# A change to a kernel

A Trainium2 kernel in raw Bass. Each change is traced through the code before it is run; then its result is given, and at the end why.

## The inputs

From the reference program:

~~~python
kernel_name = 'mk_prb_d1_jaxref_r8_3a9162'
~~~

The reference program's inputs, by name, type and shape:

~~~text
L0_attn_x: float32 [8, 512, 128]
L0_attn_norm_w: float32 [128]
L0_attn_in_proj_w: float32 [512, 128]
L0_attn_conv_w: float32 [256, 1, 4]
L0_attn_conv_b: float32 [256]
L0_attn_x_proj_w: float32 [40, 256]
L0_attn_dt_proj_w: float32 [256, 8]
L0_attn_dt_proj_b: float32 [256]
L0_attn_A_log: float32 [256, 16]
L0_attn_D_param: float32 [256]
L0_attn_out_proj_w: float32 [128, 256]
L0_ffn_w_router: float32 [8, 128]
L0_ffn_w_gate: float32 [8, 128, 352]
L0_ffn_w_up: float32 [8, 128, 352]
L0_ffn_w_down: float32 [8, 352, 128]
~~~

## The kernel

This version passes the check below. Parts that the changes do not touch are left out, as marked.

~~~python
import numpy as np
import concourse.bass as bass
from concourse import mybir
from contextlib import ExitStack
FP32 = mybir.dt.float32
FP16 = mybir.dt.float16
ALU = mybir.AluOpType
ACT = mybir.ActivationFunctionType
AX = mybir.AxisListType
def build(nc, x, norm_w, w_in, conv_w, conv_b, x_proj, dt_proj, dt_b, a_log, d_par, w_out,
          w_router, w_gu, w_dn, ident, rank8, before, tri, lanes, lanes16, xn_rows, y_slots, b_rows, out):
    P = 128
    NB, T, H = 8, 512, 128
    HW = H + 2
    TT = T // P
    NT = NB * TT
    NH = 2
    C = NH * P
    S = 16
    K = conv_w.shape[0]
    R = dt_proj.shape[0]
    E, F = w_gu.shape[0], w_gu.shape[2] // 2
    NF = 3
    FS = F // NF
    FW = F - (NF - 1) * FS
    FN = [FS] * (NF - 1) + [FW]
    NJ = 72
    assert NJ * P >= 2 * NT * P + E * (P - 1)
    CH = 4
    NXS = 5
    NW = 4
# ... lines 32 to 40 left out
    with ctx:
# ... lines 42 to 45 left out
        id_sb = sb("id_sb", [P, P])
# ... lines 47 to 77 left out
        which = sb("which", [P, NJ])
# ... lines 79 to 110 left out
        bct_full = sb("bct_full", [P, T])
        bct = bct_full[0:2 * S + R, :]
# ... lines 113 to 115 left out
        bc_sb = [sb(f"bc_sb{i}", [P, TT, 2 * S]) for i in range(2)]
# ... lines 117 to 124 left out
        h_sb = [sb(f"h_sb{i}", [P, NH, T]) for i in range(2)]
# ... lines 126 to 128 left out
        b_ring = [xn_all[:, :, :].rearrange("p n h -> p (n h)")[:, i * CH * T:(i + 1) * CH * T].rearrange("p (s t) -> p s t", t=T)
                  for i in range(2)]
        c_ring = [xh_all[:, :, :].rearrange("p n h -> p (n h)")[:, i * CH * T:(i + 1) * CH * T].rearrange("p (s t) -> p s t", t=T)
# ... lines 132 to 152 left out
        assert NH * C == T and K == TT
        bank = [ctx.enter_context(nc.psum_tensor(f"bank{i}", [P, 512], FP32)) for i in range(8)]
        DBU = bank[0:2]
        XD = bank[5]
        HT = [bank[2 + q][:, :].rearrange("p (a c) -> p a c", a=2) for q in range(2)]
        YB = bank[2:4]
        FB = bank[4:6]
        GB, UB = bank[6], bank[7]
        DAB2, DAB3 = (bank[0], bank[1]), (bank[0], bank[1], bank[5])
        XHB, LGB, MAP = bank[6], bank[7], bank[6]
        z_bank = lambda b: FB[0] if b else UB
        names = """in_taps in_first in_late in_rest sp_relu sp_one c_own0 c_own1 c_own2 c_own3 in_x0 in_x1 in_x2 in_x3 w_in0 w_in1 w_in2 w_in3 w_scaled ones rk_mm xs_in0 xs_in1
                   xs_in2 xs_in3 xs_in4 wt_set which_rdy wt_rdy xn_o0 xn_o1 xt_mm xt_rdy th_rdy ga_rdy hid_rdy dn_mm ys_rdy ys_out0 ys_out1 first0
# ... lines 166 to 172 stand in the diff
        def wait(eng, name, val):
            if val > 0:
                eng.wait_ge(s[name], val)
        SLOTS = [(1, k) for k in range(4, S)] + [(b, k) for b in (2, 3, 4) for k in range(S)] + [(5, k) for k in range(12)]
        assert len(SLOTS) == NJ
        TILE = {b * S + k: j for j, (b, k) in enumerate(SLOTS)}
        def tile(g):
            return TILE.get(g)
# ... lines 181 to 183 left out
        LATE_ROWS = {1: (24, 28), 4: (28, 32)}
        def b_turn(k):
            return {0: 4, 1: 5, 3: 6, 5: 7}.get(k)
        BY_PE = [k for k in range(1, S)] + [6 * S + k for k in (3, 5, 6, 7, 8, 9, 10, 11, 12, 13, 14, 15)] + [7 * S + k for k in range(2, S)]
        BY_POOL = [n for n in range(S, NB * S) if n not in BY_PE]
        IN_SBUF = [0] + BY_PE[:-(S - 2)] + [7 * S + 1] + BY_PE[-(S - 2):]
        def turned_before(n):
# ... lines 191 to 196 stand in the diff
        ADDED = [(b, c) for b in SUMMED for c in range(2)] + [(3, 0), (4, 0), (3, 1), (4, 1)]
        EACH = {5: [0] * 14 + [1, 2],
                6: [1, 2, 2, 1, 2, 2, 2, 2, 2, 2, 2, 2, 2, 2, 2, 1],
                7: [2, 2, 3, 2, 2, 3, 2, 2, 3, 2, 3, 2, 2, 2, 0, 0]}
        SUM_AT = {6 * S + 7: [(5, 0)], 6 * S + 9: [(5, 1)], 6 * S + 12: [(0, 0)], 6 * S + 13: [(0, 1)], 6 * S + 14: [(1, 0), (1, 1)],
                  7 * S + 6: [(2, 0)], 7 * S + 7: [(2, 1)], 7 * S + 8: [(6, 0)], 7 * S + 9: [(6, 1)]}
        COMBINE_AT = {6 * S + 14: 0, 6 * S + 15: 1, 7 * S + 8: 2}
        ADD_AT, n0 = {}, 0
        for b0, counts in EACH.items():
            for k0, n in enumerate(counts):
# ... lines 207 to 213 stand in the diff
        SKIP_AT, CONV0, TANH0, UNIT0 = 9, (6, 7), 8, 9
        PROJECT_AT = {b: 11 if b > 5 else 10 for b in range(1, NB)}
        COLS_AT = {5: 14, 6: 14}
        RAISE_AT, CORRECT_AT = ([{b: at[b == 6] for b in range(1, NB - 1)} for at in (((4, 5), (5, 7)), ((7, 8), (9, 10)))])
        DELTA_AT, SCALE_AT = ([{b: at[b == 6] for b in range(1, NB - 1)} for at in (((10, 11), (11, 12)), ((12, 13), (12, 13)))])
        def z_step(b):
            return {13: 1, 15: 0} if b == 0 else {7: 1, 11: 0} if b == 6 else {4: 1, 6: 0}
        def z_turn(b, k):
            return list(z_step(b)).index(k)
        def bank_of(b, m):
            return DAB2[m % 2] if 0 < b < 6 else DAB3[m % 3]
        def freed(b, m):
            if 0 < b < 6:
                return 2 * S * b + m - 1
            if m >= 3:
                return 2 * S * b + m - 2
            return 0 if b == 0 else 2 * S * (b - 1) + (2 * S - 1, 2 * S, 2 * S - 2 if b == 7 else 0)[m]
# ... lines 231 to 239 left out
        def _(sp):
            for i, (n0, n1) in enumerate(XP):
                if i == 1:
                    sp.wait_ge(s["in_first"], FIRST)
                sp.dma_start(x_sb[:, n0:n1, :], x_v[:, n0:n1, :]).then_inc(s[f"in_x{i}"], 16)
            for dst, src_of in ((dtw_sb, dt_proj), (wr_sb[:, :], w_router), (xp_sb[:, :, :], x_proj),
                                (a_sb[:, :, :], a_log), (rank_sb[:, :], rank8), (before_sb[:, :], before), (tri_sb[:, :, :], tri),
                                (lanes_sb[:, :], lanes), (lanes16_sb[:, :], lanes16), (d_sb[:, :], d_par), (wo_sb[:, :, :], w_out)):
                sp.dma_start(dst, src_of).then_inc(s["in_rest"], 16)
            def rows_kept(i):
                sp.wait_ge(s["xn_w"], (i + 1) * NT // 2)
                sp.wait_ge(s["wt_set"], 2)
                n = NT // 2
                sp.dma_start(xn_rows[bass.ds(i * n * P, n * P), :].rearrange("(n p) h -> p n h", p=P),
                             xn_all[:, i * n:(i + 1) * n, :]).then_inc(s[f"xn_o{i}"], 16)
            def store(j):
                wait(sp, "ys_rdy", j + 1)
                sp.dma_start(y_slots[bass.ds(j * P, P), :], ys[j % 2][:, :]).then_inc(s[f"ys_out{j % 2}"], 16)
            def weights(j):
                wait(sp, "dn_mm", j - NW + 1)
                i = j % NW
                e = sp.value_load(texp[0:1, bass.ds(j, 1)], min_val=0, max_val=E - 1)
                sp.dma_start(wgu_sb[i][:, :], w_gu[bass.ds(e, 1), :, :].rearrange("a p f -> p (a f)")).then_inc(s[f"w_in{i}"], 16)
                sp.dma_start(wd_sb[i][:, :, :].rearrange("p c h -> p (c h)"),
                             w_dn[bass.ds(e, 1), :, :].rearrange("a p f -> p (a f)")).then_inc(s[f"w_in{i}"], 16)
            sp.wait_ge(s["ones"], 1)
            def rows_out(b):
                sp.wait_ge(s["bct_rdy"], b + 1)
                sp.dma_start(b_rows[bass.ds(b * 2 * S, 2 * S), :], bct_full[0:2 * S, :]).then_inc(s["b_st"], 16)
            def rows_in(b, c):
                if c == 0:
                    sp.wait_ge(s["b_st"], 16 * (b + 1))
                m = (b - 1) * (S // CH) + c
                wait(sp, "dbu_p", pooled_before(S + CH * (m - 1)))
                sp.dma_start(b_ring[c % 2], b_rows[bass.ds(b * 2 * S + c * CH, CH), :].rearrange("(a s) t -> a (s t)", a=1).to_broadcast([P, CH * T])).then_inc(s[f"b_in{c % 2}"], 16)
            def spread_rows(dst, row, n):
# ... lines 276 to 282 stand in the diff
                    sp.wait_ge(s["b_st"], 16)
                    sp.wait_ge(s["w_scaled"], 5)
                spread_rows(own[i].rearrange("p s t -> p (s t)"), S + 2 * i, 2).then_inc(s[f"c_own{i}"], 16)
            def step(b, k):
                if k in (1, 4, 8):
                    out_rows_in(b, 1 + k // 4)
# ... lines 289 to 309 left out
            sp.wait_ge(s["xh_pe"], 4)
            out_rows_in(0, 2)
            rows_out(1)
            sp.wait_ge(s["xh_pe"], NB)
# ... lines 314 to 316 left out
            sp.wait_ge(s["acc_w"], NB)
            sp.wait_ge(s["xn_o0"], 16)
            rows_in(1, 0)
            sp.wait_ge(s["xn_o1"], 16)
            rows_in(1, 1)
            out_rows_in(1, 0)
            sp.wait_ge(s["texp_rdy"], 1)
# ... lines 324 to 328 left out
            for b in (5, 0, 1, 2, 6, 3, 4):
                if b in (5, 6):
                    sp.wait_ge(s["o_rdy"], b + 1)
                elif b in SUMMED:
                    sp.wait_ge(s["comb"], b + 1)
                else:
                    sp.wait_ge(s[f"both{b}"], 16 * TT)
                sp.dma_start(out_v[:, b * TT:(b + 1) * TT, :], acc[:, b * TT:(b + 1) * TT, :]).then_inc(s["o_out"], 16)
            for i in range(2):
                wait(sp, "o_rdy", NB + i)
                n = (NB - 1) * TT + 2 * i
                sp.dma_start(out_v[:, n:n + 2, :], acc[:, n:n + 2, :]).then_inc(s["o_out"], 16)
            sp.wait_ge(s["o_out"], 16 * (NB + 1))
        def raise_sum(eng, ops, b, hf):
            eng.wait_ge(s["sp_exp"], 2 * b + hf + 1)
            ops.tensor_tensor(sp_m[:, hf, :], sp_m[:, hf, :], sp_y[:, hf, :], ALU.add).then_inc(s["sp_sum"], 1)
        def correct(eng, ops, b, hf):
            eng.wait_ge(s["sp_corr"], b)
            eng.wait_ge(s["sp_sum"], 2 * b + hf + 1)
            ops.tensor_tensor(sp_m[:, hf, :], sp_m[:, hf, :], sp_e[:, hf, :], ALU.subtract).then_inc(s["sp_rem"], 1)
        def remainder(eng, ops, b, halves=(0, 1)):
            for hf in halves:
                raise_sum(eng, ops, b, hf)
            for hf in halves:
                correct(eng, ops, b, hf)
        def softplus(eng, ops, b, q, halves=(0, 1)):
            eng.wait_ge(s["sp_ln"], b + 2)
            wait(eng, "da_rdy", 2 * S * (b - 1))
            if b == 1:
                eng.wait_ge(s["p_rdy"], 8)
            for hf in halves:
                eng.wait_ge(s["sp_rem"], 2 * b + hf + 1)
                ops.tensor_tensor(delta[q][:, hf, :], sp_d[:, hf, :], sp_m[:, hf, :], ALU.add).then_inc(s["delta_rdy"], 1)
        def input_scale(eng, ops, b, q, halves=(0, 1)):
            if b == 2:
                eng.wait_ge(s["dut_mm"], 2)
            for hf in halves:
                eng.wait_ge(s["delta_rdy"], 2 * b + hf + 1)
                ops.tensor_tensor(du[q][:, hf, :], delta[q][:, hf, :], u_sb[b % 3][:, hf, :], ALU.mult).then_inc(s["du_rdy"], 1)
        @block.scalar
        def _(act):
            for dst, src_of in ((win_sb[:, :], w_in), (nw_sb[:, :], norm_w), (id_sb[:, :], ident)):
# ... lines 371 to 376 left out
            def xh_out(b):
                act.wait_ge(s["xh_pe"], b + 1)
                nc.scalar.activation(xhT[:, b, K - 1:], XHB[:, :], ACT.Copy).then_inc(s["xhT_c"], 1)
            def totals_out():
                act.wait_ge(s["tot_mm"], 1)
                nc.scalar.activation(totc[:, :], LGB[:, 0:2], ACT.Copy).then_inc(s["tot_out"], 1)
            def ranks_out():
                act.wait_ge(s["rk_mm"], 1)
                nc.scalar.activation(wgu_sb[2][:, 0:NT * E + E], LGB[:, 0:NT * E + E], ACT.Copy).then_inc(s["rk_out"], 1)
# ... lines 386 to 388 left out
            root(ST_ROOT, slice(0, TT))
            xh_out(0)
            def decay(n):
                b, k = n // S, n % S
                i = IN_SBUF.index(n)
                for hf in range(NH):
                    if i >= ND:
                        act.wait_ge(s["h_rdy"], 2 * IN_SBUF[i - ND] + hf + 1)
                    if k == 0:
                        act.wait_ge(s["delta_rdy"], 2 * b + hf + 1)
                    nc.scalar.activation(da_of(n)[:, hf, :], delta[b % 2][:, hf, :], ACT.Exp,
                                         scale=a_sb[:, hf, k:k + 1]).then_inc(s["da_rdy"], 1)
# ... lines 401 to 407 stand in the diff
                    act.wait_ge(s["delta_rdy"], 2 * b + hf + 1)
                nc.scalar.activation(bank_of(b, m)[:, :], delta[b % 2][:, hf, :], ACT.Exp,
                                     scale=a_sb[:, hf, k:k + 1]).then_inc(s["da_rdy"], 1)
            def scaled(n):
                b, k = n // S, n % S
                q = b % 2
                if n == 1:
                    act.wait_ge(s["dut_rdy"], 2)
                elif n - 2 in BY_PE:
                    act.wait_ge(s["dbu_rdy"], 2 * turned_before(n - 1))
                else:
                    act.wait_ge(s["h_rdy"], 2 * (n - 1))
                    if b:
                        act.wait_ge(s["dut_rdy"], 2 * (b - 4))
                for t in range(TT):
                    last = nc.scalar.activation(dbuT[k % 2][:, t, :], duT[:, t, :], ACT.Copy,
                                                scale=bc_sb[q][:, t, k:k + 1])
                last.then_inc(s["dbuT_a"], 1)
            def input_turned(i):
                if i == 1:
                    act.wait_ge(s["o_rdy"], 5)
                for c in range(2):
                    act.wait_ge(s["dut_mm"], 2 * i + c + 1)
                    at = bank[2 + c] if i == 0 else FB[1 - c]
                    nc.scalar.activation(duT[:, 2 * c:2 * c + 2, :], at[:, :].rearrange("p (a c) -> p a c", a=2),
                                         ACT.Copy).then_inc(s["dut_rdy"], 1)
            def step0(k):
# ... lines 435 to 448 left out
                if b_turn(k) is not None:
                    xh_out(b_turn(k))
                if k == 6:
                    rows(1)
                if k in (7, 8):
                    magnitudes(1, k - 7)
# ... lines 455 to 460 stand in the diff
                if k == 10:
                    corrected(1)
                    logarithm(1)
                if k == 12:
                    half_tanh(2, 0)
            def step(b, k):
# ... lines 467 to 510 left out
                if nxt is not None:
                    gate_out(nxt)
                if nn is not None:
                    slots_out(nn)
                if b == 6 and k + 2 < S and g + 2 in BY_PE:
                    decay(g + 2)
                if more:
# ... lines 518 to 523 stand in the diff
                if k in STEPS_AT[b]:
                    magnitudes(b + 1, STEPS_AT[b].index(k))
                if b < 6 and k == PROJECT_AT[b] + 1:
                    projected(b - 1)
                if b == 6 and k == LOG_AT[b]:
                    logarithm(b + 1)
                if k in (TANH0, 14) and b + 2 < NB:
                    half_tanh(b + 2, k // 14)
            def late(b, k):
                if k in STEPS_AT[b]:
                    vanishing(b + 1, STEPS_AT[b].index(k))
# ... lines 535 to 540 left out
            def z_gate(b, k):
# ... lines 542 to 545 left out
                if 0 < b < 6:
# ... lines 547 to 550 left out
                        act.wait_ge(s["dbuT_a"], S - 1)
                    nc.scalar.activation(du_t[:, hf, :], z_bank(b)[:, :], ACT.Copy)
                nc.scalar.activation(zs_sb[:, hf, :], z_bank(b)[:, :], ACT.Tanh, scale=0.5).then_inc(s["z_th"], 1)
                if 0 < b < 6:
                    act.wait_ge(s["z_th"], 2 * b + i + 1)
                    nc.scalar.activation(zs_sb[:, hf, :], zs_sb[:, hf, :], ACT.Identity, bias=sign_sb[:, 0:1]).then_inc(s["z_one"], 1)
            def projected(b):
# ... lines 558 to 563 stand in the diff
                    wait(act, "acc_mm", 2 * last - 1 + i)
                    at = y_sb if b < NB - 1 else y_end
# ... lines 566 to 571 stand in the diff
                    act.wait_ge(s["which_rdy"], 1)
                at = xs[j % NXS]
                nc.scalar.activation(wts[:, j:j + 1], at[:, H + 1:H + 2], ACT.Identity, bias=at[:, H:H + 1],
                                     scale=second[:, j:j + 1]).then_inc(s["wt_rdy"], 1)
            def gate_out(j):
                act.wait_ge(s["g_mm"], j + 1)
                wait(act, "ga_rdy", j)
                nc.scalar.activation(th[:, :], GB[0:FW, 0:NF * P], ACT.Tanh, scale=0.5).then_inc(s["th_rdy"], 1)
            def out_out(j):
# ... lines 581 to 583 left out
                nc.scalar.activation(ys[j % 2][:, :], XD[:, P:P + H], ACT.Copy, scale=wts[:, j:j + 1]).then_inc(s["ys_rdy"], 1)
            def silu(c, hf):
                act.wait_ge(s["xc_mm"], 2 * c + hf + 1)
                if hf == 0:
                    act.wait_ge(s["in_late"], 32)
                nc.scalar.activation(u_sb[c % 3][:, hf, :], FB[hf][:, :], ACT.Silu,
                                     bias=cb_sb[:, hf:hf + 1]).then_inc(s["u_rdy"], 1)
            def half_tanh(c, hf):
                act.wait_ge(s["xc_mm"], 2 * c + hf + 1)
                wait(act, "du_rdy", 2 * (c - 2))
                if c == 2:
                    act.wait_ge(s["p_rdy"], 16)
                at = u_sb[c % 3][:, hf, :]
                nc.scalar.activation(at, FB[0][:, :], ACT.Tanh, scale=0.5,
                                     bias=cbh_sb[:, hf:hf + 1]).then_inc(s["x_th"], 1)
                act.wait_ge(s["x_th"], 2 * (c - 1) + hf + 1)
                nc.scalar.activation(at, at, ACT.Identity, scale=0.5, bias=sign_sb[:, 2:3]).then_inc(s["x_half"], 1)
            def rows(c):
                act.wait_ge(s["br_mm"], c + 1)
                wait(act, "b_st", 16 * c)
                nc.scalar.activation(bct, FB[0][0:2 * S + R, :], ACT.Copy).then_inc(s["bct_rdy"], 1)
            def magnitudes(c, hf):
                if hf == 0:
                    wait(act, "delta_rdy", 2 * c)
                act.wait_ge(s["v_mm"], 2 * c + hf + 1)
                at = FB[0 if c else hf]
                if c:
                    nc.scalar.activation(sp_m[:, hf, :], at[:, :], ACT.Relu, bias=dtb_sb[:, hf:hf + 1])
                nc.scalar.activation(sp_y[:, hf, :], at[:, :], ACT.Abs, bias=dtb_sb[:, hf:hf + 1]).then_inc(s["v_out"], 1)
            def vanishing(c, hf):
                act.wait_ge(s["v_out"], 2 * c + hf + 1)
                nc.scalar.activation(sp_y[:, hf, :], sp_y[:, hf, :], ACT.Exp, scale=-1.0).then_inc(s["sp_exp"], 1)
# ... lines 616 to 624 left out
            def columns(c):
                act.wait_ge(s["bc_mm"], 1 + max(c - 5, 0))
                nc.scalar.activation(bc_sb[c % 2][:, :, :], FB[c in (0, 6)][:, :].rearrange("p (t c) -> p t c", t=TT)[:, :, 0:2 * S],
                                     ACT.Copy).then_inc(s["bc_rdy"], 1)
# ... lines 629 to 631 left out
            root(ST_NORM + ST_ROOT, slice(TT, NT))
# ... lines 633 to 642 left out
            nc.scalar.activation(cbh_sb[:, :], cb_sb[:, :], ACT.Copy, scale=0.5)
            act.wait_ge(s["a_ready"], 1)
            nc.scalar.activation(a_sb[:, :, :], a_sb[:, :, :], ACT.Copy, scale=-1.0).then_inc(s["a_ready"], 1)
# ... lines 646 to 662 left out
        def _(pool):
# ... lines 664 to 667 left out
            nc.gpsimd.memset(bct_full[:, :], 0.0).then_inc(s["x_pad"], 1)
# ... lines 669 to 685 left out
            normal(0, TT)
            pool.wait_ge(s["st"], 2 * ST_NORM)
            normal(TT, NT)
            pool.wait_ge(s["in_rest"], REST)
            nc.gpsimd.tensor_scalar(wo_sb[:, :, :], wo_sb[:, :, :], 0.5, 1.0, ALU.mult, ALU.mult).then_inc(s["w_scaled"], 1)
            for hf in range(NH):
                nc.gpsimd.tensor_scalar(dd_sb[:, hf, :], id_sb[:, :], d_sb[:, hf:hf + 1], 1.0, ALU.mult, ALU.mult).then_inc(s["dd_rdy"], 1)
            pool.wait_ge(s["xh_w"], NT)
            pool.wait_ge(s["xn_w"], NT)
            for b in range(NB):
                nc.gpsimd.tensor_tensor(acc[:, b * TT:(b + 1) * TT, :], x_sb[:, b * TT:(b + 1) * TT, :],
                                        xn_all[:, b * TT:(b + 1) * TT, 0:H], ALU.add).then_inc(s["acc_w"], 1)
# ... lines 698 to 740 left out
            pool.wait_ge(s["u_rdy"], 5)
# ... lines 742 to 752 left out
            def scaled(n):
# ... lines 754 to 756 left out
                c = k // CH
                if k % CH == 0 or n - 1 not in BY_POOL:
                    pool.wait_ge(s[f"b_in{c % 2}"], 16 * ((b - 1) * 2 + c // 2 + 1))
                if n == S:
                    pool.wait_ge(s["dbu_rdy"], 2 * (S - 2))
                    pool.wait_ge(s["hi_rdy"], 6)
                else:
                    pool.wait_ge(s["h_rdy"], 2 * (n - 1))
                nc.gpsimd.tensor_tensor(dbu[k % 2][:, :, :], du[b % 2][:, :, :],
                                        b_ring[c % 2][:, k % CH, :].unsqueeze(1).to_broadcast([P, NH, T]),
# ... lines 767 to 785 left out
            def residual(b):
                pool.wait_ge(s["o_ev"], b + 1)
                a_b = acc[:, b * TT:(b + 1) * TT, :]
                nc.gpsimd.tensor_tensor(a_b, du_t[:, 1, :].rearrange("p (t c) -> p t c", t=TT), a_b, ALU.add).then_inc(s["o_rdy"], 1)
            def front(b, q, k):
                if k in RAISE_AT[b - 1]:
                    raise_sum(pool, nc.gpsimd, b, RAISE_AT[b - 1].index(k))
                if k in CORRECT_AT[b - 1]:
                    correct(pool, nc.gpsimd, b, CORRECT_AT[b - 1].index(k))
                if k in DELTA_AT[b - 1]:
                    softplus(pool, nc.gpsimd, b, q, (DELTA_AT[b - 1].index(k),))
                if k in SCALE_AT[b - 1]:
                    input_scale(pool, nc.gpsimd, b, q, (SCALE_AT[b - 1].index(k),))
            def gathered(b, c, t):
                n = b * TT + t
                off = bass.IndirectOffsetOnAxis(ap=slot[:, c, n:n + 1], axis=0)
                name = f"{('first', 'both')[c]}{b}"
                if b in SUMMED:
                    i = SUMMED.index(b)
# ... lines 805 to 807 left out
                else:
                    if t == 0 and c:
                        pool.wait_ge(s[f"first{b}"], 16 * TT)
                    elif t == 0:
                        pool.wait_ge(s["o_rdy"], b + 1)
                    nc.gpsimd.indirect_dma_start(acc[:, n, :], None, y_slots, off, compute_op=ALU.add).then_inc(s[name], 16)
            def gathers(b, k):
                for i, ((b0, c), t) in enumerate(ADD_AT[b * S + k]):
# ... lines 816 to 822 stand in the diff
                if k == 1:
                    pool.wait_ge(s["xn_o0"], 16)
                    pool.wait_ge(s["xn_o1"], 16)
                    pool.wait_ge(s["src_rdy"], 1)
                    load(0)
                load(k)
# ... lines 829 to 840 left out
        def _(dve):
# ... lines 842 to 877 left out
            def choices():
# ... lines 879 to 883 left out
                for m, oh in ((m1, oh1), (m2, oh2)):
# ... lines 885 to 888 left out
                    last = nc.vector.tensor_tensor(oh, bcast(kk), ranks, ALU.is_equal)
                    if m is m1:
                        st(last)
                        st(nc.vector.scalar_tensor_tensor(lg, oh, -3.0e38, lg, ALU.mult, ALU.add))
                last.then_inc(s["oh_out"], 1)
# ... lines 894 to 921 left out
            norms(0, TT, 1)
            rows_normed(0, TT)
            for i in range(1, len(XP)):
                stats(i)
            norms(TT, NT, 2)
            rows_normed(TT, XH_HEAD)
            def scan(b, k, hf):
                n = b * S + k
                at = bank_of(b, 2 * k + hf)[:, :]
                dve.wait_ge(s["da_rdy"], 2 * n + hf + 1)
                if n in BY_PE:
                    dve.wait_ge(s["dbu_rdy"], 2 * turned_before(n) + hf + 1)
                    inp = at
                elif n == 0:
                    dve.wait_ge(s["dbu_0"], NH)
                    inp = dbu[0][:, hf, :]
                else:
                    wait(dve, "dbu_p", pooled_before(n) + 1)
                    inp = dbu[k % 2][:, hf, :]
# ... lines 941 to 957 stand in the diff
                    wait(dve, "acc_mm", 2 * (S * b + k - 1))
                dve.wait_ge(s["h_rdy"], 2 * (b * S + k) + hf + 1)
                nc.vector.tensor_tensor(h_sb[k % 2][:, hf, :], bank_of(b, 2 * k + hf)[:, :], row, ALU.mult).then_inc(s["p_rdy"], 1)
            def gate(b):
                wait(dve, "o_mm", b)
                dve.wait_ge(s["yb_mm"], 2 * b + 2)
                dve.wait_ge(s["z_rdy"], 2 * b + 2)
                for hf in range(NH):
                    nc.vector.tensor_tensor(g_sb[:, hf, :], zs_sb[:, hf, :], YB[hf][:, :], ALU.mult).then_inc(s["g_rdy"], 1)
            def unit(c, hf):
                dve.wait_ge(s["x_half"], 2 * (c - 1) + hf + 1)
                at = u_sb[c % 3][:, hf, :]
                nc.vector.scalar_tensor_tensor(at, FB[0][:, :], cb_sb[:, hf:hf + 1], at,
                                               ALU.add, ALU.mult).then_inc(s["u_rdy"], 1)
            def store(b, at):
                wait(dve, "o_mm", b + 1)
                a_b = acc[:, bass.ds(b * TT, TT), :]
                nc.vector.tensor_tensor(a_b, at[:, :].rearrange("p (t c) -> p t c", t=TT), a_b,
# ... lines 976 to 985 left out
            def combine(b):
                dve.wait_ge(s["part_mm"], b + 2)
                dve.wait_ge(s["o_rdy"], b + 1)
                a_b = acc[:, b * TT:(b + 1) * TT, :]
                nc.vector.tensor_tensor(a_b, (GB, UB)[(b + 1) % 2][:, :].rearrange("p (t c) -> p t c", t=TT), a_b,
# ... lines 991 to 1015 left out
                if k == 12:
                    unit(2, 0)
            def step(b, k):
                j = tile(b * S + k)
                scan(b, k, 0)
                if b >= 6:
# ... lines 1022 to 1035 stand in the diff
                    store(b - 1, GB)
                if b == 7 and k in z_step(b):
                    z_gate(b, k)
                elif b == 6 and k - 1 in z_step(b):
                    z_gate(b, k - 1)
                if k in (UNIT0, 14) and b + 2 < NB:
                    unit(b + 2, k // 14)
# ... lines 1043 to 1093 left out
            for hf in range(NH):
                wait(dve, "acc_mm", 2 * S * (b + 1) - 1 + hf)
                dve.wait_ge(s["z_rdy"], 2 * b + 2)
                nc.vector.tensor_tensor(g_sb[:, hf, :], zs_sb[:, hf, :], YB[hf][:, :], ALU.mult).then_inc(s["g_rdy"], 1)
            for i in range(2):
                wait(dve, "o_mm", b + 1 + i)
                a_b = acc[:, b * TT + 2 * i:b * TT + 2 * i + 2, :]
# ... lines 1101 to 1103 left out
        def _(pe):
            MM = nc.tensor.matmul
            wk_flat = wk_sb[:, :, :].rearrange("p k c -> p (k c)")
            def keep(at, start=True):
                MM(at, id_sb[:, :], wk_flat[:, 0:at.shape[1]], start=start, stop=True, skip_group_check=True)
            def xh_turn(b):
                if b > 0:
                    pe.wait_ge(s["xhT_c"], b)
                for t in range(TT):
                    pe.wait_ge(s["xh_w"], b * TT + t + 1)
                    last = nc.tensor.transpose(XHB[:, t * P:(t + 1) * P], xh_all[:, b * TT + t, :], id_sb[:, :])
                last.then_inc(s["xh_pe"], 1)
            def logits(b):
                pe.wait_ge(s["xhT_c"], b + 1)
                for t in range(TT):
                    MM(LGB[:, (b * TT + t) * E:(b * TT + t + 1) * E], xhT[:, b, K - 1 + t * P:K - 1 + (t + 1) * P], wr_sb[:, :],
                       start=True, stop=True).then_inc(s["lgmm"], 1)
            def totals():
                pe.wait_ge(s["sel_rdy"], 1)
                pe.wait_ge(s["ones"], 1)
                for i in range(2):
                    last = MM(LGB[:, i:i + 1], sel_v[:, i * P:(i + 1) * P], one_sb[:, :], start=True, stop=True)
                last.then_inc(s["tot_mm"], 1)
            def ranking():
                pe.wait_ge(s["tot_out"], 1)
                col = lambda i: totc[:, i:i + 1].to_broadcast([P, P])
                MM(LGB[:, 0:NT * E], before_sb[:, :], sel_v, start=True, stop=False)
                for i in range(2):
                    MM(LGB[:, 0:NT * E], col(i), tri_sb[:, i, 0:NT * E], start=False, stop=(i == 1))
                for i in range(2):
                    last = MM(LGB[:, NT * E:NT * E + E], col(i), tri_sb[:, i, NT * E:], start=(i == 0), stop=(i == 1))
                last.then_inc(s["rk_mm"], 1)
# ... lines 1136 to 1141 stand in the diff
                       stop=(g == 7 and i == NG8 - 1)).then_inc(s["map_mm"], 1)
            sel_v = sel[:, :, :].rearrange("p n e -> p (n e)")
            def dbu_turn(b, k, halves=(0, 1)):
# ... lines 1145 to 1151 stand in the diff
                    last.then_inc(s["dbu_rdy"], 1)
            def input_turn(b, q):
                pe.wait_ge(s["du_rdy"], 2 * b + 2)
                if b:
                    pe.wait_ge(s["bc_rdy"], 1 + max(b - 5, 0))
                if b == 6:
                    pe.wait_ge(s["u_rdy"], 2 * NB)
# ... lines 1159 to 1165 stand in the diff
                            at = FB[1 - i] if b else bank[2 + i]
                            last = nc.tensor.transpose(at[:, (t % 2) * C + hf * P:(t % 2) * C + (hf + 1) * P],
                                                       du[q][:, hf, t * P:(t + 1) * P], id_sb[:, :])
                    last.then_inc(s["dut_mm"], 1)
            def accumulate(n):
# ... lines 1171 to 1184 stand in the diff
                                      is_transpose=True, start=(k == 0 and t % 2 == 0 and hf == 0), stop=(k == S - 1),
                                      skip_group_check=True)
                    last.then_inc(s["acc_mm"], 1)
            def skip(b, banks=(0, 1)):
                if b == 0:
                    pe.wait_ge(s["dd_rdy"], NH)
                for i in banks:
                    for t in (2 * i, 2 * i + 1):
                        for hf in range(NH):
                            last = MM(HT[i][:, t % 2, hf * P:(hf + 1) * P], u_sb[b % 3][:, hf, t * P:(t + 1) * P], dd_sb[:, hf, :],
                                      start=False, stop=False, skip_group_check=True)
            def conv(c, hf, taps):
                at = FB[hf if c == 0 else 0]
                if 0 in taps:
                    if c in (1, 2) and hf:
                        pe.wait_ge(s["u_rdy"], 2 * c + 1)
# ... lines 1201 to 1210 left out
                for tap in taps:
                    if c == 0 and hf == 0:
                        pe.wait_ge(s["w_scaled"], 1 + K - tap)
                    last = MM(at[:, :], wk_sb[:, tap, hf * P:(hf + 1) * P], xhT[:, c, tap:tap + T],
                              start=(tap == taps[0] if c == 0 else tap == 0), stop=(tap == taps[-1] if c == 0 else tap == K - 1))
                    if tap == (0 if c == 0 else K - 1):
                        last.then_inc(s["xc_mm"], 1)
            def rows(c):
                pe.wait_ge(s["u_rdy"], 2 * c + 2)
# ... lines 1220 to 1225 left out
                for hf in range(NH):
                    last = MM(FB[0][0:2 * S + R, :], xp_sb[:, hf, :], u_sb[c % 3][:, hf, :], start=(hf == 0), stop=(hf == 1))
                last.then_inc(s["br_mm"], 1)
            def steps_mm(c, hf):
                pe.wait_ge(s["bct_rdy"], c + 1)
                if c and hf:
                    pe.wait_ge(s["v_out"], 2 * c + 1)
                MM(FB[0 if c else hf][:, :], dtw_sb[:, hf * P:(hf + 1) * P], bct_full[2 * S:2 * S + R, :],
                   start=True, stop=True).then_inc(s["v_mm"], 1)
            def columns(c):
                pe.wait_ge(s["bct_rdy"], c + 1)
# ... lines 1237 to 1243 left out
                for t in range(TT):
                    last = nc.tensor.transpose(FB[c in (0, 6)][:, t * P:(t + 1) * P], bct_full[:, t * P:(t + 1) * P], id_sb[:, :])
                last.then_inc(s["bc_mm"], 1)
# ... lines 1247 to 1261 left out
            def y_turn(b):
                pe.wait_ge(s["y_out"], 2 * b + 2)
                at = y_sb if b < NB - 1 else y_end
                for hf in range(NH):
                    for t in range(TT):
                        last = MM(YB[hf][:, t * P:(t + 1) * P], at[:, t, hf * P:(hf + 1) * P], id_sb[:, :], is_transpose=True,
                                  start=(t == 0), stop=(b < NB - 1), skip_group_check=True)
                    last.then_inc(s["yb_mm"], 1)
            def part(b, c):
# ... lines 1271 to 1279 left out
                i = SUMMED.index(b)
                pe.wait_ge(s[f"{('first', 'both')[c]}{b}"], 16 * TT)
                last = MM((GB, UB)[i % 2][:, :], id_sb[:, :], yg[i % 4][:, c, :], start=(c == 0), stop=(c == 1 and b < 5),
                          skip_group_check=True)
                if c:
                    last.then_inc(s["part_mm"], 1)
            def last_parts(c):
                b = NB - 1
                i = SUMMED.index(b)
                pe.wait_ge(s["o_rdy"], b)
                pe.wait_ge(s["comb"], 3)
                pe.wait_ge(s[f"{('first', 'both')[c]}{b}"], 16 * TT)
                for h in range(2):
                    MM((GB, UB)[h][:, 0:2 * H], id_sb[:, :], yg[i % 4][:, c, 2 * h * H:2 * (h + 1) * H], start=(c == 0), stop=False,
                       skip_group_check=True)
            def project(b, at, half=None):
                pe.wait_ge(s["g_rdy"], 2 * b + 2)
                for t in range(TT) if half is None else (2 * half, 2 * half + 1):
                    for hf in range(NH):
                        last = MM(at[:, t * H:(t + 1) * H], g_sb[:, hf, t * P:(t + 1) * P], wo_sb[:, hf, :],
# ... lines 1300 to 1309 stand in the diff
            def down(j):
                wait(pe, "hid_rdy", j + 1)
                wait(pe, "ys_rdy", j)
                wait(pe, "xt_rdy", min(j + 3, NJ))
                for c in range(NF):
                    last = MM(XD[:, P:P + H], hid[j % 2][0:FN[c], c * P:(c + 1) * P], wd_sb[j % NW][0:FN[c], c, :], start=(c == 0), stop=(c == NF - 1))
                last.then_inc(s["dn_mm"], 1)
            def gate(j):
                pe.wait_ge(s["xt_rdy"], j + 1)
                pe.wait_ge(s[f"w_in{j % NW}"], 32 * (j // NW + 1))
                wait(pe, "ga_rdy", j)
                for c in range(NF):
                    last = MM(GB[0:FW, c * P:(c + 1) * P], wgu_sb[j % NW][:, c * FS:c * FS + FW], xT[j % 2][:, :], start=True, stop=True)
                last.then_inc(s["g_mm"], 1)
            def up(j):
                wait(pe, "hid_rdy", j)
                for c in range(NF):
                    last = MM(UB[0:FW, c * P:(c + 1) * P], wgu_sb[j % NW][:, F + c * FS:F + c * FS + FW], xT[j % 2][:, :], start=True, stop=True)
                last.then_inc(s["u_mm"], 1)
            def step0(k):
                if k == 1:
                    dbu_turn(0, 2, (0,))
                    accumulate(0)
                    dbu_turn(0, 2, (1,))
                else:
# ... lines 1335 to 1338 left out
                    if k > 0:
                        accumulate(k - 1)
# ... lines 1341 to 1348 left out
                if k in SKIPPED0:
                    skip(0, (SKIPPED0.index(k),))
# ... lines 1351 to 1354 left out
                if k in (13, 14):
                    conv(2, 1, (2 * k - 26, 2 * k - 25))
                if k + 1 in z_step(0):
                    z_mm(0, k)
                if b_turn(k) is not None:
                    xh_turn(b_turn(k))
# ... lines 1361 to 1366 stand in the diff
                    keep(LGB[:, 2 * C - 2 * H + 2 * E:])
                if k >= 12:
                    keep(MAP[:, 2 * NJ:], k == 12)
                    keep(MAP[:, 2 * NJ:], False)
            def step(b, k):
                g = b * S + k
                prev, here, nxt, nn = tile(g - 1), tile(g), tile(g + 1), tile(g + 2)
                if k == 0:
                    accumulate(g - 1)
# ... lines 1376 to 1379 left out
                        input_turn(b, b % 2)
                elif g in BY_PE:
                    dbu_turn(b, k, (1,))
                if prev is not None:
                    down(prev)
                if here is not None:
# ... lines 1386 to 1395 stand in the diff
                    gate(nxt)
                if 0 < b < NB - 2 and k == SKIP_AT:
# ... lines 1398 to 1403 stand in the diff
                    if k == ROWS_AT[b]:
                        rows(b + 1)
                    if k + 1 in STEPS_AT[b]:
                        steps_mm(b + 1, STEPS_AT[b].index(k + 1))
                    if b + 2 < NB and k in CONV0:
                        conv(b + 2, 0, (2 * k - 12, 2 * k - 11))
# ... lines 1410 to 1427 left out
                elif k == PROJECT_AT[b]:
                    pe.wait_ge(s["w_scaled"], 7)
                    pe.wait_ge(s["u_rdy"], 2 * (b + 2) + 1)
# ... lines 1431 to 1438 left out
            for i in range(3):
                MM(LGB[:, :], id_sb[:, :], win_sb[:, :], start=True, stop=True)
            xh_turn(0)
            pe.wait_ge(s["xhT_c"], 1)
# ... lines 1443 to 1449 left out
            MM(bank[0][:, :], id_sb[0:2 * S, 0:1].to_broadcast([2 * S, P]), bct_full[0:2 * S, :],
# ... lines 1451 to 1465 left out
            accumulate(NB * S - 1)
            for hf in range(NH):
                pe.wait_ge(s["g_rdy"], 2 * (NB - 1) + hf + 1)
                for i in range(2):
                    for t in (2 * i, 2 * i + 1):
                        last = MM((GB, UB)[i][:, (t % 2) * H:(t % 2 + 1) * H], g_sb[:, hf, t * P:(t + 1) * P], wo_sb[:, hf, :],
                                  start=False, stop=(hf == NH - 1), skip_group_check=True)
                    if hf == NH - 1:
                        last.then_inc(s["o_mm"], 1)
# ... lines 1475 to 1529 left out
~~~

## The check

Each version is built for the chip and then run in the instruction-level simulator with its race detector on. The run must end, and the outputs must be finite and agree with the reference within bounds. A version can fail by a data race, a semaphore race, a deadlock, NaN or inf, wrong values, a read of memory that it has not written, or a refusal by the build. The simulator fills memory that was never written with NaN and refuses most reads of bytes that still belong to an earlier tile. The race detector takes semaphore waits and drains, with what follows from them, as order. Queue order serves between TensorE's matmuls and transposes, except in the row-tile case below; on another engine it does not order a compute instruction's write after an earlier compute instruction's read, whatever the distance. It also counts as data races, when nothing orders them, two engines on one PSUM bank and 32-partition quadrant, reads included; two matmuls from different row tiles of one tiling mode into one bank and quadrant; and two Pool instructions in which different Q7 cores both read or both write the same 16 partitions, the cores being counted from each operand's start partition. A wait on an engine's compute instruction covers its earlier compute instructions. Most reads of SBUF or PSUM bytes last written under another tensor's name are refused, padding included.

## Change 1, to the kernel above

~~~diff
--- before.py
+++ after.py
@@ -166,7 +166,7 @@
                    first1 first2 first3 first4 first5 first6 first7 both0 both1 both2 both3 both4 both5 both6 both7 part_mm comb dbuT_a sp_corr a_ready stats_bn st rms_rt xn_w xh_w
                    xh_pe xhT_c lgmm oh_out rt top_rdy sel_rdy tot_mm tot_out rk_out slot_rdy texp_rdy lohi_rdy lo_rdy hi_set hi_rdy map_mm src_rdy
                    exp_rt x_pad acc_w g_mm u_mm bct_rdy dbu_p row_mm dbu_0 b_st b_in0 b_in1 c_in0 c_in1
-                   br_mm dbu_rdy da_rdy h_rdy p_rdy acc_mm y_out dd_rdy xc_mm x_th x_half u_rdy v_mm
+                   br_mm dbu_rdy da_rdy h_rdy p_rdy hc_rdy cc_mm cc_rdy acc_mm y_out dd_rdy xc_mm x_th x_half u_rdy v_mm
                    v_out bc_mm bc_rdy z_mm z_rdy z_one o_ev sp_exp sp_ln sp_rem sp_w sp_sum z_th delta_rdy du_rdy
                    dut_mm dut_rdy yb_mm g_rdy o_mm o_rdy o_out""".split()
         s = {k: sem(k) for k in names}
@@ -191,6 +191,14 @@
             return sum(m < n for m in BY_PE)
         def pooled_before(n):
             return sum(m < n for m in BY_POOL)
+        BY_SCALAR = [S * b for b in range(1, NB)]
+        def by_vector(m):
+            return m - sum(min(max(m - 2 * n, 0), 2) for n in BY_SCALAR)
+        def bank_read(eng, m):
+            if m > 0 and (m - 1) // 2 in BY_SCALAR:
+                wait(eng, "h_rdy", m)
+            else:
+                wait(eng, "p_rdy", by_vector(m))
         def da_of(n):
             return da[IN_SBUF.index(n) % ND]
         SUMMED = [5, 0, 1, 2, 6, 7]
@@ -207,7 +215,8 @@
                 ADD_AT[b0 * S + k0] = [(ADDED[i // TT], i % TT) for i in range(n0, n0 + n)]
                 n0 += n
         assert n0 == 2 * NT
-        SKIPPED = {6: (1, 2), 7: (2, 4)}
+        SKIPPED = {6: (2, 3), 7: (2, 4)}
+        COLUMN_TILE = {TILE[(b - 1) * S + (7 if b == 2 else 5)]: b for b in range(2, 6)}
         ROWS_AT = {b: 1 if b == 6 else 0 for b in range(NB - 1)}
         STEPS_AT = {b: (4, 6) if b == 6 else (2, 3) for b in range(NB - 1)}
         LOG_AT = {b: 10 if b == 6 else 9 for b in range(NB - 1)}
@@ -276,7 +285,7 @@
                 src_of = b_rows[bass.ds(row, n), :].rearrange("(a s) t -> a (s t)", a=1).to_broadcast([P, n * T])
                 return sp.dma_start(dst, src_of)
             def out_rows_in(b, c):
-                wait(sp, "p_rdy", 2 * S * b + 2 * CH * (c - 1) if b else 0)
+                wait(sp, "p_rdy", by_vector(2 * S * b + 2 * CH * (c - 1)) if b else 0)
                 spread_rows(c_ring[c % 2], b * 2 * S + S + c * CH, CH).then_inc(s[f"c_in{c % 2}"], 16)
             def own_rows(i):
                 if i == 0:
@@ -401,7 +410,7 @@
             def decay_bank(n, hf):
                 b, k = n // S, n % S
                 m = 2 * k + hf
-                wait(act, "p_rdy", freed(b, m))
+                bank_read(act, freed(b, m))
                 if b == 6 and m == 2:
                     act.wait_ge(s["dut_rdy"], 3)
                 if k == 0:
@@ -455,6 +464,7 @@
                     vanishing(1, k - 7)
                 if k == 8:
                     totals_out()
+                    own_columns(1)
                 if k == 9:
                     spread_choices()
                     rounded(1)
@@ -518,6 +528,8 @@
                     late(b, k)
                 if b == 6 and k in z_step(b):
                     z_gate(b, k)
+                if g - 1 in BY_SCALAR:
+                    multiplied(g - 1)
             def early(b, k):
                 if k == ROWS_AT[b] + 1:
                     rows(b + 1)
@@ -558,6 +570,22 @@
                 act.wait_ge(s["o_mm"], b + 1)
                 act.wait_ge(s["z_rdy"], 2 * b + 3)
                 nc.scalar.activation(du_t[:, 1, :], FB[0][:, :], ACT.Copy).then_inc(s["o_ev"], 1)
+            def multiplied(n):
+                b, k = n // S, n % S
+                i0 = BY_SCALAR.index(n)
+                if 0 < b < 6:
+                    act.wait_ge(s["cc_rdy"], b)
+                for i in range(2):
+                    act.wait_ge(s["acc_mm"], 2 * n + i + 1)
+                    for t in (2 * i, 2 * i + 1):
+                        last = nc.scalar.activation(HT[i][:, t % 2, :], HT[i][:, t % 2, :], ACT.Copy,
+                                                    scale=bc_sb[b % 2][:, t, S + k:S + k + 1])
+                    last.then_inc(s["hc_rdy"], 1)
+            def own_columns(c):
+                act.wait_ge(s["cc_mm"], c)
+                at = XHB if c == 1 else XD
+                nc.scalar.activation(bc_sb[c % 2][:, :, S:S + 1], at[:, 2 * P:3 * P].rearrange("p (t c) -> p t c", t=TT)[:, :, S:S + 1],
+                                     ACT.Copy).then_inc(s["cc_rdy"], 1)
             def y_evac(b):
                 last = (b + 1) * S if b < NB - 1 else (NB - 1) * S + TURNED + 1
                 for i in range(2):
@@ -566,6 +594,8 @@
                     nc.scalar.activation(at[:, 2 * i:2 * i + 2, :], HT[i], ACT.Copy).then_inc(s["y_out"], 1)
             def slots_out(j):
                 act.wait_ge(s["xt_mm"], j + 1)
+                if j in COLUMN_TILE:
+                    own_columns(COLUMN_TILE[j])
                 wait(act, "u_mm", j - 1)
                 nc.scalar.activation(xT[j % 2][:, :], XD[:, 0:P], ACT.Copy).then_inc(s["xt_rdy"], 1)
                 if j == 0:
@@ -816,7 +846,7 @@
                     if i == 0:
                         pool.wait_ge(s["h_rdy"], 2 * (S * b + k) + 1)
                     else:
-                        pool.wait_ge(s["p_rdy"], 2 * (S * b + k) + i)
+                        pool.wait_ge(s["p_rdy"], by_vector(2 * (S * b + k) + i))
                     gathered(b0, c, t)
             scaled(S)
             def first_loads(k):
@@ -941,17 +971,23 @@
                 if b == NB - 1 and k == 1 and hf == 0:
                     dve.wait_ge(s["dut_rdy"], 6)
                 elif b == NB - 1 and k == 1:
-                    wait(dve, "p_rdy", 2 * S * b + 1)
-                nc.vector.tensor_tensor_scan(at, da_of(n)[:, hf, :] if n in IN_SBUF else at, inp, 0.0,
+                    bank_read(dve, 2 * S * b + 1)
+                to = at
+                if n in BY_SCALAR:
+                    to = h_sb[k % 2][:, hf, :]
+                    wait(dve, "acc_mm", 2 * (n - 1))
+                nc.vector.tensor_tensor_scan(to, da_of(n)[:, hf, :] if n in IN_SBUF else at, inp, 0.0,
                                              ALU.mult, ALU.add).then_inc(s["h_rdy"], 1)
             def product(b, k, hf):
                 c = k // CH
+                if b * S + k in BY_SCALAR:
+                    return
                 if b == 0 and c < 2:
                     if k % 2 == 0 and hf == 0:
                         dve.wait_ge(s[f"c_own{k // 2}"], 16)
                     row = own[k // 2][:, k % 2, :]
                 else:
-                    if k % CH == 0 and hf == 0:
+                    if hf == 0 and (k % CH == 0 or b * S + k - 1 in BY_SCALAR):
                         dve.wait_ge(s[f"c_in{c % 2}"], 16 * ((b - 1) * 2 + c // 2 + 2) if b else 16)
                     row = c_ring[c % 2][:, k % CH, :]
                 if hf == 0:
@@ -1022,14 +1058,14 @@
                     scan(b, k, 1)
                 if j is not None:
                     first_product(j)
+                if k == 1:
+                    gate(b - 1)
                 product(b, k, 0)
                 if b < 6:
                     scan(b, k, 1)
                 if j is not None:
                     second_product(j)
                 product(b, k, 1)
-                if k == 0:
-                    gate(b - 1)
                 if b == 1 and k == 0:
                     sources()
                 if b > 5 and k == PROJECT_AT[b] + 1:
@@ -1136,6 +1172,8 @@
             def inverse(g):
                 pe.wait_ge(s["lo_rdy"], g + 1)
                 pe.wait_ge(s["hi_rdy"], g + 1)
+                if g == 0:
+                    pe.wait_ge(s["cc_rdy"], 1)
                 at = g // (NT // NG8) * NJ
                 for i in range(NG8):
                     MM(MAP[:, at:at + NJ], lo_oh[g % NSLOT][:, :, i], hi_val[g % NSLOT][:, :, i], start=(g == 0 and i == 0),
@@ -1145,7 +1183,7 @@
                 n = b * S + k
                 pe.wait_ge(s["dbuT_a"], turned_before(n) + 1)
                 for hf in halves:
-                    wait(pe, "p_rdy", freed(b, 2 * k + hf))
+                    bank_read(pe, freed(b, 2 * k + hf))
                     at = bank_of(b, 2 * k + hf)
                     for t in range(TT):
                         last = nc.tensor.transpose(at[:, t * P:(t + 1) * P], dbuT[k % 2][:, t, hf * P:(hf + 1) * P], id_sb[:, :])
@@ -1159,7 +1197,7 @@
                 if b == 7:
                     pe.wait_ge(s["z_rdy"], 2 * b)
                     pe.wait_ge(s["o_rdy"], b - 1)
-                    wait(pe, "p_rdy", 2 * b * S - 2)
+                    bank_read(pe, 2 * b * S - 2)
                 for i in range(2):
                     for t in (2 * i, 2 * i + 1):
                         for hf in range(NH):
@@ -1171,14 +1209,16 @@
                 b, k = n // S, n % S
                 if b == NB - 1 and k > TURNED:
                     for hf in range(NH):
-                        wait(pe, "p_rdy", 2 * n + hf + 1)
+                        wait(pe, "p_rdy", by_vector(2 * n + hf + 1))
                         MM(YB[hf][:, :], id_sb[:, :], h_sb[k % 2][:, hf, :], start=False, stop=(k == S - 1),
                            skip_group_check=True).then_inc(s["acc_mm"], 1)
                     return
-                wait(pe, "p_rdy", 2 * (n + 1))
+                bank_read(pe, 2 * (n + 1))
                 if k == 0:
                     wait(pe, "g_rdy", 2 * b)
                 for i in range(2):
+                    if n - 1 in BY_SCALAR:
+                        pe.wait_ge(s["hc_rdy"], 2 * BY_SCALAR.index(n - 1) + i + 1)
                     for t in (2 * i, 2 * i + 1):
                         for hf in range(NH):
                             last = MM(HT[i][:, t % 2, hf * P:(hf + 1) * P], h_sb[k % 2][:, hf, t * P:(t + 1) * P], id_sb[:, :],
@@ -1300,10 +1340,21 @@
                                   start=(hf == 0 and half is None), stop=(hf == 1), skip_group_check=True)
                 if half != 0:
                     last.then_inc(s["o_mm"], 1)
+            def own_columns(c):
+                pe.wait_ge(s["bct_rdy"], c + 1)
+                if c == 1:
+                    pe.wait_ge(s["xhT_c"], NB)
+                at = XHB if c == 1 else XD
+                for t in range(TT):
+                    last = nc.tensor.transpose(at[:, 2 * P + t * 2 * S:2 * P + (t + 1) * 2 * S], bct_full[0:2 * S, t * P:(t + 1) * P],
+                                               id_sb[0:2 * S, 0:2 * S])
+                last.then_inc(s["cc_mm"], 1)
             def slots_turn(j):
                 pe.wait_ge(s[f"xs_in{j % NXS}"], 16 * (j // NXS + 1))
                 wait(pe, "xt_rdy", j)
                 wait(pe, "ys_rdy", j - 2)
+                if j in COLUMN_TILE:
+                    own_columns(COLUMN_TILE[j])
                 if j == 0:
                     pe.wait_ge(s["p_rdy"], 2 * S - 2)
                 nc.tensor.transpose(XD[:, 0:P], xs[j % NXS][:, 0:H], id_sb[:, :]).then_inc(s["xt_mm"], 1)
@@ -1361,6 +1412,7 @@
                 for i in LOGITS_AT.get(k, ()):
                     logits(i)
                 if k == 7:
+                    own_columns(1)
                     steps_mm(1, 0)
                     steps_mm(1, 1)
                 if k in (0, 4):
@@ -1386,10 +1438,12 @@
                     up(here)
                 if b == NB - 1 and k == TURNED + 2:
                     y_turn(b)
-                if k > 0:
+                if k > 2:
                     accumulate(g - 1)
                 if g + 1 in BY_PE:
                     dbu_turn(b, k + 1, (0,))
+                if k in (1, 2) and b > 5:
+                    accumulate(g - 1)
                 if b >= NB - 2 and k in SKIPPED[b]:
                     skip(b, (SKIPPED[b].index(k),))
                 if nxt is not None:
@@ -1398,6 +1452,8 @@
                     skip(b)
                 if nn is not None:
                     slots_turn(nn)
+                if k in (1, 2) and b < 6:
+                    accumulate(g - 1)
                 if k == 0:
                     y_turn(b - 1)
                 if b < NB - 1:
~~~

### Trace

1. Hunks in order.
   - Semaphores `hc_rdy`, `cc_mm`, `cc_rdy` are added.
   - `BY_SCALAR` = 16, 32, …, 112. `by_vector` and `bank_read` re-count `p_rdy`.
   - `SKIPPED[6]` becomes (2, 3). `COLUMN_TILE` is added.
   - `out_rows_in`, `decay_bank`, the Pool gathers, DVE scan, `dbu_turn`, `input_turn` and `accumulate` change their waits.
   - ScalarE gains `multiplied` (in place on HT, banks 2 and 3) and `own_columns` (bank 6 or 5 into `bc_sb`).
   - DVE scans of k=0 write `h_sb[0]`, their products vanish, and `gate(b-1)` moves from k=0 to k=1.
   - PE gains `own_columns`. `inverse(0)` waits `cc_rdy`. `accumulate` at k=1, 2 moves later.

2. Counting. The products removed are 2 per n in `BY_SCALAR`. `by_vector(33)` = 33-1 = 32, `by_vector(34)` = 32, `by_vector(35)` = 33, and the product (1,1,0) is indeed the 33rd increment. At b=7, `by_vector(222)` = 222-12 = 210, matching six dropped pairs. For a scalar index, `bank_read(m)` waits `h_rdy` m: m=33 means scan (1,0,0) is done, which is the only reader of that bank now. The `p_rdy` waits still printed as constants (8, 16, `2*S-2`) lie in b=0, before any drop.

3. Bank release. For b=1, `freed(1,2)` = 33 gives `h_rdy` 33, and m=2 reuses bank 0 of m=0. `freed(1,4)` = 35 gives `p_rdy` 33, product (1,1,0). For b=6, m=3 gives 193, index 96, so `h_rdy` 193, and `bank_of(6,3)` equals `bank_of(6,0)`. For b=7, m=4 gives 226, scan (7,0,1), the last reader of bank 1. The DVE write at (7,1,1) goes to bank 0 after `bank_read(dve, 225)`, which waits `h_rdy` 225. Each release names the true last reader.

4. Does the scan into `h_sb[0]` overwrite data PE still reads? `wait(dve, "acc_mm", 2 * (n - 1))` covers accumulate(n-2), the previous user of slot 0. Accumulate(n) waits `h_rdy` 2n+2 through `bank_read(pe, 2 * (n + 1))`. The next writer, product k=2, waits `acc_mm` 2(n+1), so accumulate(n) has finished reading. The slot is safe both ways.

5. The multiply. Accumulate(16b) opens HT with start at k=0, and the fp32 transposes set the written bits. `multiplied` waits `acc_mm` 2n+i+1 per bank, then rewrites each [P, 256] half with `scale=bc_sb[b % 2][:, t, S + k:S + k + 1]`. HT partitions are times, so a per-partition scale is C at that time. Accumulate(16b+1) waits `hc_rdy` 2·idx+i+1 before touching bank i. The Trainium skill says ScalarE writes leave the written bits alone, so k=1 adds onto the scaled value. ScalarE fp32 PSUM reads and writes are legal.

6. Does anything add into HT before the multiply? For b=1..5 `skip` runs at k=9. For b=6 the old (1, 2) would have put the D term in at k=1, but (2, 3) places it in step 2, and `if k in (1, 2) and b > 5: accumulate(g - 1)` precedes it there. That accumulate(97) waits both `hc_rdy` counts. For b=7 skip at 2 follows accumulate(113) likewise. D is not scaled.

7. YB is the same pair of banks. `y_turn(b-1)` ends PE step (b,0), DVE `gate(b-1)` reads it in step 1, and accumulate(16b) waits `g_rdy` 2b. Neither PE nor ScalarE can meet the DVE reads there. The later `zs_sb` rewrite at k≥4 by ScalarE comes after its own `acc_mm` wait in `multiplied`, which implies `g_rdy`.

8. `own_columns(1)`. PE waits `xhT_c` 8, so every `xh_out` has left bank 6, and `bct_rdy` 2. It writes columns 256:384 as four [128, 32] outputs, from [32, 128] inputs with a 32×32 identity. ScalarE reads column S+0 of each after `cc_mm` 1. The next bank-6 writers are `inverse(0)`, which waits `cc_rdy` 1, and `keep(MAP…)` at k≥12. Could `keep` come while ScalarE still reads? By step 12 PE has passed `dbuT_a` waits for turned tiles, whose ScalarE instructions appear to follow the step-8 read. The calls that place `scaled` in `step0` are left out, but that order is the natural one.

9. `own_columns(2..5)`. Tiles are j = 3, 17, 33, 49. PE first waits `xt_rdy` j and `ys_rdy` j-2, which covers ScalarE's `out_out(j-3)` on bank 5. `down(j-2)` needs `xt_rdy` j+1, so no later bank-5 write starts before ScalarE has copied the column and then xT. `bct_rdy` c+1 comes from `rows(c)` at ScalarE step (c-1, 1), and PE asks at step (c-1, 3) or (1, 5). `rows(c+1)` overwrites `bct` only after `br_mm`, later in PE order.

10. `bc_sb` hazards. `multiplied` at b=1..5 waits `cc_rdy` b. At b=6 and 7 there is no such wait; is the read after `columns` unordered on ScalarE? `input_turn` waits `bc_rdy`, and its call sits ahead of accumulate(16b), whose `acc_mm` ScalarE waits on. `columns(6)` over the column read by multiplied(64) follows PE's `hc_rdy` wait through `bc_mm`. `own_columns(c)` over multiplied(c-2) follows through `cc_mm`. All are ordered.

11. Row tiles. The K=32 transposes go to banks 6 and 5; the neighbouring `steps_mm`, reading partitions from 32, writes bank 4. These neighbouring row tiles therefore do not share a bank, and full-height transposes are another mode.

12. Deadlock, b=2, k=1. DVE runs scan(…,0), `first_product`, then `gate(1)`, which needs PE's step-0 `y_turn`. PE runs up, gate(nxt), which needs `ga_rdy` from that `first_product`, then `slots_turn`, then accumulate(32) on `g_rdy`. PE's `slots_turn(15)` waits for `slots_out(14)` and `out_out(12)`, which ScalarE issues before `multiplied(32)`, so it is not blocked. For b=7, PE's `dbu_turn(7,2,(0,))` precedes accumulate(112) and needs `scaled(114)` from ScalarE before `multiplied(112)`; `multiplied` stands at the end of the step, though the `scaled` call is left out. No printed cycle appears.

13. C rows. Product k=0 no longer waits `c_in0`; `b * S + k - 1 in BY_SCALAR` makes k=1 wait the same value. The next fill of that slot waits `by_vector(32b+8)`, after product (b,3). The count stays exclusive.

14. No fault is found. The riskiest access is ScalarE's in-place HT write between two PE accumulations, closed by `pe.wait_ge(s["hc_rdy"], …)` and by the `acc_mm` wait. Residual risk is in unprinted order of `scaled` and unprinted `p_rdy` waits. The forecast is a pass.

Verdict before the run: it passes the check (chance of passing: 79 in 100).

### Result

The version passed the check. It also gave the right result on a Trainium2 chip.

## Why change 1 passed

A near version failed with a data race:

~~~text
RaceCondition: Single-core race (core 0)
WRITE(bank0) without proper synchronization with prior op READ(bank0) which is DVE instruction #767, but this WRITE is only synchronized with DVE instructions through #765.
Prior Instruction I-6953 : DVE TensorScalarPtr wait:S[acc_mm]>=222 out=[dt.float32@h_sb0_set:[[1024, 128], [1, 512]]] in=[dt.float32@bank0_set:[[512, 128], [1, 512]], 0, dt.float32@dbu0_set:[[1024, 128], [1, 512]]] op0=AluOpType.mult reverse0=False op1=AluOpType.add reverse1=False apply_transpose=False is_tensor_scalar_addr=False is_scalar_tensor_tensor=True is_tensor_tensor_scan=True negate_second_output=False  update:S[h_rdy]++1
[cut]
~~~

From that version to this one:

~~~diff
--- before.py
+++ after.py
@@ -972,5 +972,5 @@
                     dve.wait_ge(s["dut_rdy"], 6)
                 elif b == NB - 1 and k == 1:
-                    wait(dve, "p_rdy", by_vector(2 * S * b + 1))
+                    bank_read(dve, 2 * S * b + 1)
                 to = at
                 if n in BY_SCALAR:
~~~

The likeliest place to break was the wait before DVE's scan (7,1,1). `bank_of(7, 3)` is `DAB3[0]`, bank 0, and 113 is not in `BY_SCALAR`, so `to = at` writes that bank. Its last reader is scan (7,0,0), because `bank_of(7, 0)` is bank 0 too and the change drops product (7,0,0). This version waits with `bank_read(dve, 2 * S * b + 1)`: m = 225, 224 // 2 = 112 is in `BY_SCALAR`, so it waits for `h_rdy` 225, exactly what scan (7,0,0) brings.

The near version waited for `p_rdy` at `by_vector(225)` = 225 - 13 = 212, equal to `by_vector(224)`, so it was met by product (6,15,1), before the scan. Its message fits: the prior read has `wait:S[acc_mm]>=222` = 2·(112 - 1), output `h_sb0`, inputs `bank0` and `dbu0`, and increments `h_rdy`, which is scan (7,0,0). The WRITE was covered only through #765, not #767. The message does not name the writer; since only this wait differs, it is likely scan (7,1,1).

The deciding rule is the stated check: outside TensorE, queue order does not order a compute instruction's write after an earlier compute instruction's read. Whether the near version would go wrong on a chip was not run.

The trace in hindsight. Step 3 decided it: it puts the (7,1,1) write in bank 0 after `h_rdy` 225, the line the near version lacked. Step 14 ranked the in-place HT write as riskiest, and steps 5 and 6 closed that properly too; step 4 closes the `h_sb[0]` slot. One slip: step 7's "`y_turn(b-1)` ends PE step (b,0)"; for b below 7 the `if b < NB - 1:` block follows, with `rows(b + 1)` at k = 0 when b is 1 to 5. It changes nothing. Step 8's order of `keep` after the column read, and step 12's `ga_rdy` source and `scaled` call, rested on left-out lines. The pass settles those doubts for the simulator, and the chip run gave the right result.

To carry over. When a change removes some increments of a counting semaphore, recount every wait on it, same-engine write-after-read waits included: where the removed instruction was the last reader of a PSUM bank, the next write there must be ordered after the reader that remains, here by moving the wait to that reader's semaphore.
